# A change to a kernel

A Trainium2 kernel in raw Bass. Each change is traced through the code before it is run; then its result is given, and at the end why.

## The inputs

From the reference program:

~~~python
kernel_name = 'mk_conv_attn_hybrid_d2_conv_nhwc128_r4_824e5c'
~~~

The reference program's inputs, by name, type and shape:

~~~text
x: float32 [16, 16, 16, 32]
L0_conv_w_qkv: float32 [32, 384]
L0_conv_w_out: float32 [128, 32]
L0_conv_b_out: float32 [32]
L0_conv_g_ln: float32 [32]
L0_conv_b_ln: float32 [32]
L1_attn_Wq: float32 [32, 32]
L1_attn_Wk: float32 [32, 32]
L1_attn_Wv: float32 [32, 32]
L1_ffn_W: float32 [32, 32]
L1_ffn_V: float32 [32, 32]
L1_ffn_gamma: float32 [32]
L1_ffn_beta: float32 [32]
~~~

## The kernel

This version passes the check below. Parts that the changes do not touch are left out, as marked.

~~~python
from contextlib import ExitStack
import numpy as np
import concourse.bass as bass
from concourse import mybir
ALU = mybir.AluOpType
ACT = mybir.ActivationFunctionType
F32 = mybir.dt.float32
BF16 = mybir.dt.bfloat16
I32 = mybir.dt.int32
AX_X = mybir.AxisListType.X
P = 128
def conv_attn_rnn(nc, x, w_qkv, w_out, b_out, g_ln, b_ln, w_q, w_k, w_v, w_ffn, v_ffn, gamma, beta, out):
    B, HH, WW, C = x.shape
    T = HH * WW
    G = P // C
    R = B // G
    HALVES = T // P
    HEADS = w_out.shape[0] // C
    TW = HALVES * P
# ... lines 20 to 25 left out
    assert (P, G, R, HALVES, HEADS) == (128, 4, 4, 2, 4)
    STRIDE = 4
    CHUNKS = T // STRIDE
    WARM = 11
# ... lines 30 to 36 left out
    with ExitStack() as ctx:
        def sb(name, shape, dt=F32):
            return ctx.enter_context(nc.sbuf_tensor(name, shape, dt))
        def sem(name):
            return ctx.enter_context(nc.semaphore(name))
        pair = [ctx.enter_context(nc.psum_tensor(f"pair{i}", [P, 2, 512], F32)) for i in range(2)]
        bank = [pair[i // 2][:, i % 2] for i in range(4)]
# ... lines 44 to 53 left out
        wout_bd = sb("wout_bd", [P, HEADS, C])
        wv_t = sb("wv_t", [P, 2, 2, C])
        proj = sb("proj", [P, HEADS, 4 * C + 2])
# ... lines 57 to 67 left out
        score_bd = sb("score_bd", [P, P])
        table_in = sb("table_in", [P, 1])
        idle_b = sb("idle_b", [P, P], BF16)
        ident = sb("ident", [P, P])
        ident_b = sb("ident_b", [P, P], BF16)
        perm = sb("perm", [P, STRIDE, P // STRIDE])
        rep_id = sb("rep_id", [C, G, C])
        negid_b = sb("negid_b", [P, P], BF16)
        mask_sum = sb("mask_sum", [P, P + 1])
        blockmask = mask_sum[:, 0:P].rearrange("p (h c) -> p h c", h=HEADS)
# ... lines 78 to 83 stand in the diff
        sel_s = sb("sel_s", [P, HALVES, P], BF16)
        mask_ts = sb("mask_ts", [P, P], BF16)
        mask_st = sb("mask_st", [P, P], BF16)
        gn_stats = sb("gn_stats", [P, R, 6])
        gn_mv = sb("gn_mv", [P, R, 2])
        gn_log = sb("gn_log", [P, R])
        gn_rs = sb("gn_rs", [P, R])
        xnT = sb("xnT", [P, R, TW])
        xnT_b = sb("xnT_b", [P, R, TW], BF16)
        xn1 = sb("xn1", [P, R, HALVES, G, 2 * C])
# ... lines 94 to 100 left out
        qsum_r = sb("qsum_r", [P, R, G, HALVES * HEADS])
        z4 = sb("z4", [P, R, G * HALVES, HEADS * C])
# ... lines 103 to 106 left out
        ln_mean = sb("ln_mean", [P, 3, R, G * HALVES])
# ... lines 108 to 111 left out
        t1 = sb("t1", [P, R, G * HALVES, C])
        tc = sb("tc", [P, 2, R, G * HALVES, C])
        tn = sb("tn", [P, R, HALVES, G, C])
        tn2 = sb("tn2", [P, R, HALVES, P + 1])
        tnT = sb("tnT", [P, R, TW])
        tnT_b = sb("tnT_b", [P, R, TW], BF16)
        uT = sb("uT", [P, R, TW])
        uT_b = sb("uT_b", [P, R, TW], BF16)
        v1 = sb("v1", [P, R, HALVES, G, 2 * C])
        smax_b = sb("smax_b", [P, R, G, C], BF16)
        sshift = sb("sshift", [P, R, P], BF16)
# ... lines 123 to 129 stand in the diff
        moments = sb("moments", [P, P + 1])
        w_all = sb("w_all", [P, P])
        products = sb("products", [P, G, C])
        bn_sc = sb("bn_sc", [P, 8])
        vsum = sb("vsum", [P, 2])
        wxn = sb("wxn", [P, STRIDE, R, CHUNKS])
        ys = sb("ys", [P, STRIDE, R, CHUNKS])
        warm = sb("warm", [P, WARM, R, CHUNKS + LEAD])
        resid = eqk[:, 0, 0:CHAINS, :].rearrange("p n (m g c) -> p n m g c", m=STRIDE, g=G)
        out_tok = sb("out_tok", [P, G, CHAINS, STRIDE, C])
# ... lines 140 to 156 left out
        s_const = sem("s_const")
# ... lines 158 to 184 left out
        s_gramS = sem("s_gramS")
        s_ctx = sem("s_ctx")
        s_ctxS = sem("s_ctxS")
        s_out = sem("s_out")
        s_z4 = sem("s_z4")
        s_z = sem("s_z")
        s_t1 = sem("s_t1")
        s_sqin = [sem(f"s_sqin{n}") for n in range(3)]
        s_sq = [sem(f"s_sq{n}") for n in range(3)]
        s_ve = [sem(f"s_ve{n}") for n in range(3)]
# ... lines 195 to 200 stand in the diff
        s_tn_l = sem("s_tn_l")
        s_tn = [sem(f"s_tn{n}") for n in range(2)]
        s_T = sem("s_T")
        s_tnT = sem("s_tnT")
        s_tnTb = sem("s_tnTb")
        s_u = sem("s_u")
        s_uT = sem("s_uT")
        s_uTb = sem("s_uTb")
        s_v1 = sem("s_v1")
        s_maxB = sem("s_maxB")
# ... lines 211 to 214 left out
        s_expB = sem("s_expB")
        s_pv = sem("s_pv")
        s_pvT = sem("s_pvT")
        s_pvk = sem("s_pvk")
        s_attn = sem("s_attn")
        s_T2 = sem("s_T2")
        s_tn2T = sem("s_tn2T")
        s_wx = sem("s_wx")
        s_wxS = sem("s_wxS")
# ... lines 224 to 232 left out
        s_full = sem("s_full")
# ... lines 234 to 244 left out
        s_mm = sem("s_mm")
        s_state = sem("s_state")
        s_kept = sem("s_kept")
        def place(s):
            at = (s - WARM) // STRIDE
            return (s - WARM) % STRIDE, at, max(0, -at)
        def step_by_step(engine):
            engine.wait_ge(s_flag, 1)
            return engine.If(engine.value_load(again[0:1, 0:1], min_val=0, max_val=P) > 0)
        xbank = [bank[4], bank[5], bank[6], bank[5]]
# ... lines 255 to 262 stand in the diff
            return parts[s][:, c, 0:RPC * CHUNKS].rearrange("p (r j) -> p r j", r=RPC)[:, :, 0:CHUNKS - place(s)[2]]
        def turned(m):
            return (opair, parts[WARM + 1], opair, parts[WARM + 2])[m][:, :, 0:P]
        def heads_of(r):
            return z4[:, r].rearrange("p k n -> p (k n)").rearrange("p (i f n) -> p i f n", i=2, f=2)
        def neg_bank(r):
            return bank[7] if r == 0 else bank[5]
        by_chunk = out.rearrange("(g c f) q (j m) k -> g (f q j) c m k", g=G, c=CHAINS, m=STRIDE)
        def store(engine, gs, ms, n):
            engine.wait_ge(s_fin, n)
# ... lines 273 to 276 left out
        def _(sp):
            def load(r):
                for h in range(HALVES):
                    sp.dma_start(x_tok[:, h, r],
# ... lines 281 to 283 left out
            sp.dma_start(w_raw[:, 0:3 * P], w_qkv).then_inc(s_wraw, 16)
            load(1)
            load(2)
            sp.dma_start(wout_sb[:], w_out).then_inc(s_wout, 16)
            sp.dma_start(brow[:], b_out.partition_broadcast(P)).then_inc(s_wout, 16)
            load(3)
            sp.dma_start(gln_bc[:], g_ln.partition_broadcast(P)).then_inc(s_lnp, 16)
            sp.dma_start(bln_bc[:], b_ln.partition_broadcast(P)).then_inc(s_lnp, 16)
            for n, w in enumerate((w_q, w_k, w_v, w_ffn, v_ffn)):
                sp.dma_start(w_raw[:, 3 * P + n * C:3 * P + (n + 1) * C], w).then_inc(s_wsmall, 16)
            for n, w in enumerate((gamma, beta)):
# ... lines 295 to 304 stand in the diff
                                 t2[:, r, h * G:(h + 1) * G].rearrange("p g c -> p (g c)")).then_inc(s_res[r // RPC], 16)
            residual_out(0)
            residual_out(1)
            residual_out(2)
            residual_out(3)
            store(sp, slice(0, G), slice(0, 2), 2)
            store(sp, slice(0, G // 2), slice(2, STRIDE), 5)
            with step_by_step(sp):
                store(sp, slice(0, G), slice(0, STRIDE), 9)
                sp.wait_ge(s_stored, 16 * (STORES + 1))
            sp.wait_ge(s_stored, 16 * STORES)
        @block.gpsimd
        def _(pool):
            count = [0]
            def link(ins):
                count[0] += 1
                ins.then_inc(s_pool, 1)
                pool.wait_ge(s_pool, count[0])
            def select(t, op, fill, base, pattern, mult=1):
                return pool.affine_select(out=t, in_=t, compare_op=op, fill=fill, base=base,
                                          pattern=pattern, channel_multiplier=mult)
            link(pool.memset(ident[:], 0.0))
# ... lines 327 to 332 stand in the diff
                link(select(blockmask[:], ALU.is_ge, 0.0, 0, [[-C, HEADS], [0, C]]))
                select(blockmask[:], ALU.is_ge, 0.0, C - 1, [[C, HEADS], [0, C]], -1).then_inc(s_const, 1)
            def gn_cast(r):
                pool.wait_ge(s_xnT, r + 1)
                pool.tensor_copy(xnT_b[:, r], xnT[:, r]).then_inc(s_xnTb, 1)
            def tnT_cast(r):
                pool.wait_ge(s_tnT, r + 1)
                pool.tensor_copy(tnT_b[:, r], tnT[:, r]).then_inc(s_tnTb, 1)
            def residual_bias(r):
                pool.wait_ge(s_lnp, 32)
                pool.wait_ge(s_x[r], 16 * HALVES)
                pool.tensor_tensor(xb[:, r].rearrange("p (h g) c -> p h g c", h=HALVES), x_tok[:, :, r],
                                   bln_bc[:, None, None, :].broadcast_to([P, HALVES, G, C]), ALU.add).then_inc(s_xb, 1)
            def permutation():
                link(pool.memset(perm[:], 0.0))
                select(perm[:], ALU.not_equal, 1.0, 0, [[-1, STRIDE], [-STRIDE, P // STRIDE]]).then_inc(s_perm, 1)
            def triangles():
                link(pool.memset(mask_ts[:], 0.0))
                link(select(mask_ts[:], ALU.is_ge, MASKED, 0, [[-1, P]]))
                link(pool.memset(mask_st[:], 0.0))
# ... lines 353 to 356 left out
            def averages():
                link(pool.memset(groupavg[:], 0.0))
                for g in range(G - 1):
                    link(select(groupavg[:], ALU.not_equal, 1.0 / G, -C * g, [[0, G], [-1, C]]))
                select(groupavg[:], ALU.not_equal, 1.0 / G, -C * (G - 1), [[0, G], [-1, C]]).then_inc(s_const, 1)
            def heads(r):
                pool.wait_ge(s_z4, 2 * (r + 1))
                w = heads_of(r)
                link(pool.tensor_tensor(w[:, :, 0], w[:, :, 0], w[:, :, 1], ALU.add))
                w = w[:, :, 0].rearrange("p i (h a n) -> p i h a n", h=HALVES, a=2)
                pool.tensor_tensor(z[:, r].rearrange("p (h i a) c -> p i h a c", h=HALVES, i=2),
                                   w[:, :, :, :, 0:C], w[:, :, :, :, C:2 * C], ALU.add).then_inc(s_z, 1)
            def scale_heads(r):
                pool.wait_ge(s_lnp, 32)
                pool.wait_ge(s_z, r + 1)
                link(pool.tensor_tensor(zg[:, r], z[:, r], gln_bc[:, None, :].broadcast_to([P, 8, C]), ALU.mult))
            def bc(t):
                return t[:, :, None].broadcast_to([P, G * HALVES, C])
            def residual_in(r):
                pool.wait_ge(s_xb, r + 1)
                pool.wait_ge(s_rs[0], r + 1)
                link(pool.tensor_tensor(zg[:, r], zg[:, r], bc(ln_rs[:, 0, r]), ALU.mult))
                pool.tensor_tensor(t1[:, r], zg[:, r], xb[:, r], ALU.add).then_inc(s_t1, 1)
# ... lines 380 to 385 stand in the diff
            def normalize_2(r):
                pool.wait_ge(s_ve[2], r + 1)
                link(pool.tensor_tensor(ln_rs[:, 2, r], ln_ve[:, 2, r], halfneg[:], ALU.pow))
                pool.tensor_tensor(tn2[:, r, :, 0:P].rearrange("p h (g c) -> p h g c", g=G),
                                   tc[:, 1, r].rearrange("p (h g) c -> p h g c", g=G),
                                   bc(ln_rs[:, 2, r]).rearrange("p (h g) c -> p h g c", g=G), ALU.mult).then_inc(s_tn[1], 1)
            gn_cast(1)
            block_diagonal()
            gn_cast(2)
# ... lines 395 to 413 left out
            tnT_cast(1)
            heads(3)
            scale_heads(3)
            residual_in(3)
            tnT_cast(2)
            tnT_cast(3)
            add_attention(0)
            center_2(0)
            normalize_2(0)
# ... lines 423 to 428 stand in the diff
            for c in range(CHAINS):
                rr = slice(c * RPC, (c + 1) * RPC)
                pool.wait_ge(s_y[c], STEPS)
                pool.tensor_tensor(diff[:, rr], warm[:, WARM - 1, rr, 1:CHUNKS], ys[:, STRIDE - 1, rr, 0:CHUNKS - 1],
                                   ALU.subtract).then_inc(s_diff, 1)
            with step_by_step(pool):
                with pool.Fori(0, CHUNKS) as j:
                    pool.wait_ge(s_state, (j + 1) * STRIDE + 1)
                    pool.tensor_copy(ys[:, :, :, bass.ds(j, 1)],
                                     state[:].rearrange("p r m -> p m r")[:, :, :, None]).then_inc(s_kept, 1)
        @block.scalar
        def _(act):
            def evac(dst, src, ready, n, done):
                act.wait_ge(ready, n)
                act.copy(dst, src).then_inc(done, 1)
            act.preload_act_table_set("natural_log_exp_and_others")
            def wqk_cast():
                evac(wqk4_b[:], bank[0][:, 0:2 * P], s_rep, 1, s_wqkb)
            def wqk_out():
                evac(wqk4[:], bank[0][:, 0:2 * P], s_rep, 1, s_wqk4)
            def sel_out_qk():
                act.wait_ge(s_rows32, 1)
                n = HALVES * HEADS
                act.copy(sel_q[:].rearrange("p h e c -> p (h e) c"), rows32[:, 0:n, None].broadcast_to([P, n, C]))
                act.copy(sel_k[:], rows32[:, n:n + 1].broadcast_to([P, P])).then_inc(s_sel, 1)
            def sel_out_s():
                act.wait_ge(s_rows32, 1)
                act.copy(sel_s[:], rows32[:, 0:HALVES, None].broadcast_to([P, HALVES, P])).then_inc(s_sel, 1)
# ... lines 457 to 468 left out
            def xn1_out(r):
                evac(xn1[:, r, :, :, 0:C], xbank[r][:, 0:256].rearrange("p (h g c) -> p h g c", h=2, g=G),
# ... lines 471 to 474 left out
            def square(n, src, r):
                if n == 2 and r >= 2:
                    act.wait_ge(s_sqin_l, r - 1)
# ... lines 478 to 483 left out
            def gram_out(r):
                evac(gram[:, r].rearrange("p b n -> p (b n)"), gbank[r][:, 0:2 * P], s_gram, r + 1, s_gramS)
            def tnT_out(r):
                evac(tnT[:, r], tbank[r][:, 0:TW], s_T, r + 1, s_tnT)
            def uTb_out(r):
                evac(uT_b[:, r], bank[4][:, 0:TW], s_u, r + 1, s_uTb)
            def uT_out(r):
                evac(uT[:, r], bank[4][:, 0:TW], s_u, r + 1, s_uT)
            def v1_out(r):
                evac(v1[:, r, :, :, 0:C], bank[4][:, 256:512].rearrange("p (h g c) -> p h g c", h=2, g=G),
# ... lines 494 to 499 stand in the diff
                    act.wait_ge(s_out, 2 * (r + 1))
                act.activation(probsT[:, r, g], bank[g][:, 0:3 * P], ACT.Exp).then_inc(s_expB, 1)
            def tn2T_out(r):
                evac(tn2T[:, r], wbank[r][:, 0:TW], s_T2, r + 1, s_tn2T)
            def ffn_out(r):
                evac(wxT[:, r], wbank[r][:, 0:TW], s_wx, r + 1, s_wxS)
            logs = [0]
            def rstd(n, r):
                act.wait_ge(s_ve[n], r + 1)
# ... lines 509 to 515 left out
            def all_out():
                evac(w_all[:], bank[1][:, 0:P], s_wall, 1, s_wallS)
# ... lines 518 to 521 left out
            def small4_out():
                evac(small4[:], bank[7][:, 0:5 * C + 2], s_rep, 2, s_small4)
# ... lines 524 to 592 left out
            values_out(0)
# ... lines 594 to 600 left out
            exp_b(2, 3)
            uT_out(3)
            v1_out(3)
            values_out(1)
            square_2(0)
            tn2T_out(0)
            exp_b(3, 0)
            exp_b(3, 1)
            exp_b(3, 2)
            exp_b(3, 3)
# ... lines 611 to 617 stand in the diff
            ffn_out(1)
            square_2(3)
            rstd(2, 3)
            all_out()
            sigmoid_table()
            tn2T_out(2)
            ffn_out(2)
            tn2T_out(3)
            ffn_out(3)
            for s in range(STEPS):
                m, at, j0 = place(s)
                for c in range(CHAINS):
                    rr = slice(c * RPC, (c + 1) * RPC)
                    dst = warm[:, s, rr, j0:CHUNKS] if s < WARM else ys[:, s - WARM, rr, :]
                    if s == 0:
# ... lines 633 to 635 left out
                        act.wait_ge(s_wxS, R)
# ... lines 637 to 652 left out
        def _(dve):
            count = [0]
            def link(ins):
                count[0] += 1
                ins.then_inc(s_dve, 1)
                dve.wait_ge(s_dve, count[0])
            dve.memset(idle_b[:], 1.0).then_inc(s_idle, 1)
# ... lines 660 to 669 left out
            dve.tensor_copy(ident_b[:], ident[:])
            link(dve.tensor_scalar(negid_b[:], ident[:], -1.0, None, ALU.mult))
            dve.tensor_reduce(rows32[:], ident[:].rearrange("p (g c) -> p c g", g=G), AX_X, ALU.max).then_inc(s_rows32, 1)
            def gn_stats_of(r):
                dve.wait_ge(s_xT, r + 1)
                link(dve.bn_stats(gn_stats[:, r], xbank[r][:, 0:TW]))
                dve.bn_aggr(gn_mv[:, r], gn_stats[:, r]).then_inc(s_gnve, 1)
            def gn_apply(r):
                dve.wait_ge(s_gnrs, r + 1)
                dve.tensor_scalar(xnT[:, r], xbank[r][:, 0:TW], gn_mv[:, r, 0:1], gn_rs[:, r:r + 1],
                                  ALU.subtract, ALU.mult).then_inc(s_xnT, 1)
            def weights_1():
                dve.wait_ge(s_const, 1)
                dve.wait_ge(s_wout, 32)
                link(dve.tensor_reduce(wout_sum[:], wout_sb[:], AX_X, ALU.add))
                link(dve.tensor_scalar(wout_sum[:], wout_sum[:], 1.0 / C, None, ALU.mult))
                link(dve.tensor_scalar(wout_c[:], wout_sb[:], wout_sum[:, 0:1], ATTN_SCALE, ALU.subtract, ALU.mult))
                dve.tensor_tensor(wout_bd[:], wout_c[:, None, :].broadcast_to([P, HEADS, C]), blockmask[:],
                                  ALU.mult).then_inc(s_wprep, 1)
            def bias_rows():
                dve.wait_ge(s_const, 1)
                dve.wait_ge(s_wout, 32)
                for b in range(2):
                    dve.tensor_tensor(ctxo[:, b, :, 2 * C:2 * C + 2],
                                      blockmask[:, 0:2, 0:1].rearrange("p h o -> p o h").broadcast_to([P, G, 2]),
                                      blockmask[:, 2:4, 0:1].rearrange("p h o -> p o h").broadcast_to([P, G, 2]), ALU.add)
                link(dve.tensor_reduce(bsum[:], brow[:], AX_X, ALU.add))
                link(dve.tensor_scalar(bsum[:], bsum[:], 1.0 / C, None, ALU.mult))
                for a in range(2):
                    at = 2 * C * a + C
                    dve.tensor_scalar(proj[at:at + 1, 0, 2 * C * a:2 * C * a + C], brow[at:at + 1, :], bsum[at:at + 1, 0:1],
                                      None, ALU.subtract)
                    ins = dve.memset(proj[at:at + 1, :, 4 * C + a:4 * C + a + 1], 1.0)
                ins.then_inc(s_brow, 1)
            def weights_2():
                dve.wait_ge(s_wpe, 1)
                dve.tensor_copy(wv_t[:, :, 0, :], bank[7][:, None, 0:C].broadcast_to([P, 2, C])).then_inc(s_wev, 1)
            def weights_3():
                dve.wait_ge(s_wpe, 2)
                for a in range(2):
                    for f in range(2):
                        at = 2 * C * a + C * f
                        ins = dve.tensor_copy(proj[2 * C * a:2 * C * a + C, f::2, at:at + C],
                                              bank[7][2 * C * a:2 * C * a + C, 0:P].rearrange("p (e c) -> p e c", e=HEADS)[:, f::2])
                ins.then_inc(s_wev, 1)
            def weights_4():
                dve.wait_ge(s_small4, 1)
                dve.tensor_tensor(small_bd[:], small4[:, 0:5 * C].rearrange("p (n c) -> p n c", n=5)[:, :, None, :]
                                  .broadcast_to([P, 5, G, C]), blockmask[:, None].broadcast_to([P, 5, G, C]),
                                  ALU.mult).then_inc(s_wprep, 1)
            def recurrence_start():
                dve.wait_ge(s_small4, 1)
                link(dve.tensor_reduce(vsum[:, 0:1], small4[:, 4 * C:5 * C], AX_X, ALU.add))
                dve.scalar_tensor_tensor(out=vsum[:, 1:2], in0=vsum[:, 0:1], scalar=FIRST, in1=bet4,
                                         op0=ALU.mult, op1=ALU.add)
                dve.memset(warm[:, :, :, 0:LEAD], 0.0).then_inc(s_rows, 1)
            def max_a(r, i):
                dve.wait_ge(s_maxA, r * G + 2 * i + 2)
                dve.tensor_reduce(max_b16[:, r, 2 * i:2 * i + 2, 0:HALVES * HEADS],
                                  pair[i][:, :, 0:256].rearrange("p g (n d) -> p g n d", d=C), AX_X, ALU.max)
                dve.tensor_reduce(max_b16[:, r, 2 * i:2 * i + 2, HALVES * HEADS], pair[i][:, :, 256:512],
# ... lines 731 to 734 left out
            def contexts(r):
# ... lines 736 to 740 left out
                link(dve.reciprocal(rk, m[:, :, 4 * C:4 * C + 2]))
                dve.tensor_tensor(ctxo[:, r % 2, :, 0:2 * C].rearrange("p (b a) n -> p b a n", b=2),
                                  m[:, :, 0:4 * C].rearrange("p b (a n) -> p b a n", a=2),
                                  rk[:, :, :, None].broadcast_to([P, 2, 2, 2 * C]), ALU.mult).then_inc(s_ctxS, 1)
            def heads(r, i):
# ... lines 746 to 748 left out
                link(dve.reciprocal(rq, o[:, :, :, 2 * C:2 * C + 2]))
                dve.tensor_tensor(heads_of(r)[:, i].rearrange("p f (k s c) -> p f k s c", k=4, s=2),
                                  o[:, :, :, 0:2 * C].rearrange("p f k (s c) -> p f k s c", s=2),
                                  rq[:, :, :, :, None].broadcast_to([P, 2, 4, 2, C]), ALU.mult).then_inc(s_z4, 1)
            def bc(t):
                return t[:, :, None].broadcast_to([P, G * HALVES, C])
            def variance(n, r):
                dve.wait_ge(s_sq[n], r + 1)
                ins = dve.tensor_reduce(ln_sum[:, n, r], sq[:, n % 2, r], AX_X, ALU.add)
                if n == 2 and r < 2:
                    link(ins)
                    ins = dve.tensor_scalar(ln_ve[:, n, r], ln_sum[:, n, r], 1.0 / C, EPS, ALU.mult, ALU.add)
                ins.then_inc(s_ve[n], 1)
            def mean(n, src, r):
                link(dve.tensor_reduce(ln_mean[:, n, r], src[:, r], AX_X, ALU.add))
                return dve.tensor_scalar(ln_mean[:, n, r], ln_mean[:, n, r], 1.0 / C, None, ALU.mult)
            def center(n, src, r, done):
                link(dve.tensor_reduce(ln_mean[:, n, r], src[:, r], AX_X, ALU.add))
                dve.scalar_tensor_tensor(out=tc[:, n - 1, r], in0=bc(ln_mean[:, n, r]), scalar=-1.0 / C, in1=src[:, r],
                                         op0=ALU.mult, op1=ALU.add).then_inc(done, 1)
            def normalize(n, r):
                if n == 2:
                    dve.wait_ge(s_rs_l, r - 1)
                    dve.tensor_tensor(tn2[:, r, :, 0:P].rearrange("p h (g c) -> p h g c", g=G),
                                      tc[:, 1, r].rearrange("p (h g) c -> p h g c", g=G),
                                      bc(ln_rs[:, 2, r]).rearrange("p (h g) c -> p h g c", g=G), ALU.mult).then_inc(s_tn_l, 1)
                else:
                    dve.wait_ge(s_rs[n], r + 1)
                    dve.tensor_tensor(tn[:, r].rearrange("p h g c -> p (h g) c"), tc[:, 0, r],
                                      bc(ln_rs[:, 1, r]), ALU.mult).then_inc(s_tn[0], 1)
            def gain(r):
                dve.wait_ge(s_t1, r + 1)
                center(1, t1, r, s_sqin[1])
            def max_b(r, i):
                dve.wait_ge(s_maxB, r * G + 2 * i + 2)
                dve.tensor_reduce(smax_b[:, r, 2 * i:2 * i + 2, 0], pair[i][:, :, 0:P], AX_X, ALU.max)
                dve.tensor_reduce(smax_b[:, r, 2 * i:2 * i + 2, 1], pair[i][:, :, P:3 * P],
                                  AX_X, ALU.max).then_inc(s_redB, 1)
# ... lines 787 to 802 stand in the diff
            def moments_out():
                dve.wait_ge(s_gram2, 1)
                dve.tensor_tensor(moments[:], bank[0][:, 0:P + 1], mask_sum[:], ALU.mult).then_inc(s_moments, 1)
            gn_stats_of(0)
            gn_apply(0)
            gn_stats_of(1)
            gn_apply(1)
            gn_stats_of(2)
            max_a(0, 0)
            max_a(0, 1)
            weights_2()
            gn_apply(2)
# ... lines 815 to 820 stand in the diff
            max_a(1, 0)
            max_a(1, 1)
            weights_4()
            shift_a(1)
            recurrence_start()
            contexts(0)
            heads(0, 0)
            max_a(2, 0)
            max_a(2, 1)
            shift_a(2)
# ... lines 831 to 865 left out
            shift_b(2)
            attend(0)
            variance(1, 3)
            normalize(1, 3)
            mean_2(0)
            max_b(3, 0)
            max_b(3, 1)
            shift_b(3)
            attend(1)
# ... lines 875 to 886 stand in the diff
            normalize(2, 3)
            moments_out()
            dve.wait_ge(s_bnp, 1)
            link(dve.tensor_scalar(bn_sc[:, 2:3], bank[7][:, P:P + 1], -1.0 / ROWS, None, ALU.mult))
            dve.scalar_tensor_tensor(out=products[:], in0=bank[7][:, 0:P].rearrange("p (g c) -> p g c", g=G), scalar=1.0,
                                     in1=small4[:, 3 * C:4 * C][:, None, :].broadcast_to([P, G, C]),
                                     op0=ALU.mult, op1=ALU.mult, accum_out=bn_sc[:, 1:2])
            link(dve.tensor_scalar(bn_sc[:, 3:4], bank[7][:, P:P + 1], bn_sc[:, 2:3], ROWS * EPS, ALU.mult, ALU.add))
            dve.tensor_tensor(bn_sc[:, 0:1], bn_sc[:, 1:2], bn_sc[:, 3:4], ALU.add).then_inc(s_bnve, 1)
            dve.wait_ge(s_bnrs, 1)
            link(dve.scalar_tensor_tensor(out=bn_sc[:, 4:5], in0=bn_sc[:, 5:6], scalar=ROWS ** 0.5, in1=gam4,
                                          op0=ALU.mult, op1=ALU.mult))
            dve.scalar_tensor_tensor(out=bn_sc[:, 7:8], in0=bn_sc[:, 4:5], scalar=bn_sc[:, 2:3], in1=vsum[:, 1:2],
                                     op0=ALU.mult, op1=ALU.add).then_inc(s_bnsc, 1)
            dve.scalar_tensor_tensor(out=bn_sc[:, 6:7], in0=bn_sc[:, 4:5], scalar=bn_sc[:, 2:3], in1=bet4,
                                     op0=ALU.mult, op1=ALU.add).then_inc(s_bnsc, 1)
            dve.wait_ge(s_bnsc, 2)
            dve.wait_ge(s_wxS, R)
            def seed(s):
# ... lines 906 to 908 left out
                dve.tensor_scalar(parts[s][:, :, 0:RPC * CHUNKS].rearrange("p c (r h j) -> p c r h j", r=RPC, h=HALVES),
                                  wxT[:].rearrange("p (c r) (h m j) -> p m c r h j", c=CHAINS, h=HALVES, m=STRIDE)
                                  [:, place(s)[0]], bn_sc[:, 4:5], bn_sc[:, 6:7], ALU.mult, ALU.add).then_inc(s_seed, 1)
            dve.wait_ge(s_full, 1)
# ... lines 913 to 916 left out
            def residual(m, c, ready):
                dve.wait_ge(s_yT, ready)
                return dve.tensor_tensor(out_tok[:, :, c, m].rearrange("p g c k -> p c g k"), turned(m)[:, c].rearrange("p c (g k) -> p c g k", g=G),
                                         resid[:, c, m], ALU.add)
# ... lines 921 to 929 left out
            link(dve.tensor_reduce(worst[:, 0:1], diff[:].rearrange("p r j -> p (r j)"), AX_X, ALU.max,
# ... lines 931 to 934 left out
            with step_by_step(dve):
                for m in range(STRIDE):
                    ins = dve.tensor_scalar(wxn[:, m].rearrange("p r (h j) -> p r h j", h=HALVES),
                                            wxT[:].rearrange("p r (h m j) -> p m r h j", h=HALVES, m=STRIDE)[:, m],
                                            bn_sc[:, 4:5], bn_sc[:, 6:7], ALU.mult, ALU.add)
# ... lines 940 to 944 left out
        def _(pe):
            def rows(t, g):
                return t[C * g:C * (g + 1)]
            def awake(at):
                pe.matmul(bank[at][:], idle_b[:], idle_b[:, 0:1].broadcast_to([P, 512]), start=True, stop=True)
            rep = rep_id[:].rearrange("p g c -> p (g c)")
            def x_in(r):
# ... lines 952 to 956 left out
                for h in range(HALVES):
                    ins = pe.transpose(xbank[r][:, h * P:(h + 1) * P], x_tok[:, h, r].rearrange("p g c -> p (g c)"),
                                       ident[:])
                ins.then_inc(s_xT, 1)
            def x_back(r):
                pe.wait_ge(s_xnT, r + 1)
                for h in range(HALVES):
                    ins = pe.transpose(xbank[r][:, h * P:(h + 1) * P], xnT[:, r, h * P:(h + 1) * P], ident[:])
# ... lines 965 to 968 left out
            def value_weights():
                pe.wait_ge(s_wraw, 16)
                pe.wait_ge(s_ident, 2)
                pe.transpose(bank[7][:, 0:C], w_raw[:, 2 * P:3 * P], ident[0:C, 0:C]).then_inc(s_wpe, 1)
# ... lines 973 to 982 left out
            def small_blocks():
# ... lines 984 to 986 left out
                for n in range(3):
                    ins = pe.transpose(bank[7][:, (n + 1) * P:(n + 2) * P], bd[2 + n], ident[:])
# ... lines 989 to 1026 left out
            def shifts_a(r, i):
# ... lines 1028 to 1035 left out
                for g in gs:
                    pe.matmul(bank[g][:, 256:512].rearrange("p (h n) -> p h n", h=HALVES), rows(sel_k, g)[:],
                              rows(ashift, g)[:, r, None, :].broadcast_to([C, HALVES, P]),
# ... lines 1039 to 1055 left out
            def contexts(r):
# ... lines 1057 to 1061 left out
                for b in range(2):
                    for e in range(HEADS):
# ... lines 1064 to 1066 left out
            def outs(r, i):
# ... lines 1068 to 1076 left out
                for a in range(2):
                    for h in range(HALVES):
                        for f in range(2):
                            at = slice(2 * C * f, 2 * C * (f + 1))
                            ins = pe.matmul(opair[:, f, n * (2 * h + a):n * (2 * h + a + 1)],
                                            eqk[at, r, 2 * i + a, h * P:(h + 1) * P], ctxo[at, r % 2, 2 * i + a, :],
                                            start=True, stop=True)
                ins.then_inc(s_out, 1)
            def turn(r):
# ... lines 1086 to 1094 left out
                for h in range(HALVES):
                    ins = pe.transpose(tbank[r][:, h * P:(h + 1) * P], tn[:, r, h].rearrange("p g c -> p (g c)"),
                                       ident[:])
                ins.then_inc(s_T, 1)
            def project(r):
                if r:
                    pe.wait_ge(s_v1, r)
                pe.wait_ge(s_tnT, r + 1)
                pe.matmul(bank[4][:, 0:TW], score_bd[:], tnT[:, r], start=True, stop=True)
# ... lines 1104 to 1107 left out
            def max_b(r, i):
# ... lines 1109 to 1113 left out
                if r:
                    pe.wait_ge(s_expB, (r - 1) * G + gs[1] + 1)
# ... lines 1116 to 1138 left out
            def scores(r, i):
# ... lines 1140 to 1142 left out
                for ks in range(HALVES):
                    for g in gs:
                        pe.matmul(bank[g][:, 256 * ks:256 * ks + TW - ks * P], rows(tnT, g)[:, r, ks * P:(ks + 1) * P],
                                  rows(uT, g)[:, r, ks * P:TW], start=(ks == 0), stop=True,
                                  skip_group_check=(ks == 1))
            def masks(r, i):
                for g in (2 * i, 2 * i + 1):
                    for ks in range(HALVES):
                        pe.matmul(bank[g][:, 256 * ks:256 * ks + P], ident_b[:], mask_st[:],
                                  start=False, stop=True, skip_group_check=True)
            def shifts_b(r, i):
# ... lines 1154 to 1157 left out
                for ks in range(HALVES):
                    for qs in range(ks, HALVES):
                        at = 256 * ks + (qs - ks) * P
                        for g in gs:
                            ins = pe.matmul(bank[g][:, at:at + P], rows(sel_s, g)[:, qs], rows(sshift, g)[:, r],
                                            start=False, stop=True, skip_group_check=True)
                            if ks == HALVES - 1:
                                ins.then_inc(s_st, 1)
            def values(r, b):
                if r == 0:
                    pe.wait_ge(s_pad, 1)
                    pe.wait_ge(s_z4, 2 * R)
                elif r < 3:
                    pe.wait_ge(s_attn, r)
# ... lines 1172 to 1190 stand in the diff
                    pe.wait_ge(s_tn[1], r + 1)
                else:
                    pe.wait_ge(s_tn_l, r - 1)
                if r == 0:
# ... lines 1195 to 1203 stand in the diff
                ins.then_inc(s_T2, 1)
            def ffn_all():
                pe.wait_ge(s_wts, 1)
                pe.wait_ge(s_const, 2)
                pe.wait_ge(s_expB, R * G)
                pe.matmul(bank[1][:, 0:P], groupavg[:].rearrange("p g c -> p (g c)"), wT_bd, start=True,
                          stop=True).then_inc(s_wall, 1)
            def gram_2(r):
                if r < 2:
                    pe.wait_ge(s_tn[1], r + 1)
                else:
                    pe.wait_ge(s_tn_l, r - 1)
                if r == 0:
                    pe.wait_ge(s_expB, R * G)
                for h in range(HALVES):
                    ins = pe.matmul(bank[0][:, 0:P + 1], tn2[:, r, h, 0:P], tn2[:, r, h, :],
                                    start=(r == 0 and h == 0), stop=(r == R - 1 and h == HALVES - 1))
                if r == R - 1:
                    ins.then_inc(s_gram2, 1)
            def ffn_moments():
                pe.wait_ge(s_moments, 1)
                pe.wait_ge(s_wallS, 1)
                pe.matmul(bank[7][:, 0:P + 1], w_all[:], moments[:], start=True, stop=True).then_inc(s_bnp, 1)
            def ffn(r):
                pe.wait_ge(s_tn2T, r + 1)
                pe.matmul(wbank[r][:, 0:TW], wT_bd, tn2T[:, r], start=True, stop=True).then_inc(s_wx, 1)
            pe.wait_ge(s_idle, 1)
            awake(7)
            awake(7)
            awake(7)
            awake(7)
            awake(7)
            awake(7)
# ... lines 1237 to 1259 stand in the diff
            keys(0, 0)
            x_in(3)
            keys(0, 1)
            shifts_a(0, 0)
            shifts_a(0, 1)
            projection()
            max_a(1, 0)
            max_a(1, 1)
            x_back(3)
            small_rows()
# ... lines 1270 to 1343 left out
            values_back(0)
# ... lines 1345 to 1357 left out
            values_back(1)
            scores(3, 0)
            masks(3, 0)
            neg_b(3)
            scores(3, 1)
            masks(3, 1)
            turn_2(0)
            shifts_b(3, 0)
            shifts_b(3, 1)
            values(2, 0)
            ffn(0)
            values(2, 1)
# ... lines 1370 to 1397 stand in the diff
                j0 = place(s)[2]
                for c in range(CHAINS):
                    rr = slice(c * RPC, (c + 1) * RPC)
                    src = warm[:, s - 1, rr, j0:CHUNKS] if s <= WARM else ys[:, s - 1 - WARM, rr, :]
                    pe.wait_ge(s_y[c], s)
                    if c == 0:
                        pe.wait_ge(s_seed, s)
                    pe.matmul(part(c, s), vT_bd, src, start=False, stop=True,
                              skip_group_check=True).then_inc(s_pre[c], 1)
                if s > WARM:
# ... lines 1408 to 1417 left out
            with step_by_step(pe):
                pe.wait_ge(s_wxn, 1)
                with pe.Fori(0, CHUNKS) as j:
                    for m in range(STRIDE):
                        pe.matmul(bank[m % 4][:, 0:R], ident[:], wxn[:, m, :, bass.ds(j, 1)], start=True, stop=False)
# ... lines 1423 to 1449 left out
~~~

## The check

Each version is built for the chip and then run in the instruction-level simulator with its race detector on. The run must end, and the outputs must be finite and agree with the reference within bounds. A version can fail by a data race, a semaphore race, a deadlock, NaN or inf, wrong values, a read of memory that it has not written, or a refusal by the build. The simulator fills memory that was never written with NaN and refuses most reads of bytes that still belong to an earlier tile.

## Change 1, to the kernel above

~~~diff
--- before.py
+++ after.py
@@ -78,6 +78,7 @@
         groupavg = sb("groupavg", [P, G, C])
         ones_f = sb("ones_f", [P, 1])
         halfneg = sb("halfneg", [P, 8])
+        inv_c = sb("inv_c", [P, 8])
         rows32 = sb("rows32", [P, C], BF16)
         sel_q = sb("sel_q", [P, HALVES, HEADS, C], BF16)
         sel_k = sb("sel_k", [P, P], BF16)
@@ -123,7 +124,10 @@
         probsT = eqk[:, :, :, 0:3 * P]
         pvT = z4[:].rearrange("p r k c -> p r (k c)")[:, :, 0:2 * TW].rearrange("p r (b t) -> p r b t", b=2)
         psum_r = sb("psum_r", [P, R, G * HALVES])
-        attn = sb("attn", [P, R, G * HALVES, C])
+        attn = sb("attn", [P, 2, G * HALVES, C])
+        attn_c = sb("attn_c", [P, 2, G * HALVES, C + 2])
+        mean_c = sb("mean_c", [P, 2, G * HALVES])
+        centre = sb("centre", [P, HEADS, C])
         t2 = sb("t2", [P, R, G * HALVES, C])
         tn2T = sb("tn2T", [P, R, TW])
         wxT = sb("wxT", [P, R, TW])
@@ -195,6 +199,7 @@
         s_rs = [sem(f"s_rs{n}") for n in range(3)]
         s_log = sem("s_log")
         s_t2 = sem("s_t2")
+        s_centre = sem("s_centre")
         s_mean = sem("s_mean")
         s_sqin_l = sem("s_sqin_l")
         s_rs_l = sem("s_rs_l")
@@ -255,8 +260,9 @@
         assert R == 4
         tbank = [bank[4], bank[5], bank[6], bank[6]]
         gbank = [bank[4], bank[4], bank[4], bank[5]]
-        vbank = [bank[7], bank[7], bank[7], bank[5]]
-        wbank = [bank[6], bank[4], bank[6], bank[4]]
+        vbank = [bank[7], bank[7], bank[7]]
+        vhalf = [bank[5], bank[4]]
+        wbank = [bank[6], bank[7], bank[2], bank[3]]
         parts = [(pair[0], pair[1], mid_pair)[s % 3] for s in range(STEPS)]
         vote_bank = parts[STEPS - 1][:, 0]
         def part(c, s):
@@ -295,10 +301,7 @@
                 at = 3 * P + 5 * C + n
                 sp.dma_start(w_raw[:, at:at + 1], w.rearrange("(c a) -> c a", a=1)).then_inc(s_wsmall, 16)
             def residual_out(r):
-                if r < 2:
-                    sp.wait_ge(s_t2, r + 1)
-                else:
-                    sp.wait_ge(s_sqin_l, r - 1)
+                sp.wait_ge(s_t2, r + 1)
                 for h in range(HALVES):
                     at = (r % RPC) * CHUNKS + h * (CHUNKS // 2)
                     sp.dma_start(resid[at:at + CHUNKS // 2, r // RPC].rearrange("j m g c -> j m (g c)"),
@@ -327,6 +330,7 @@
             select(ident[:], ALU.not_equal, 1.0, 0, [[-1, P]]).then_inc(s_ident, 1)
             link(pool.memset(rep_id[:], 0.0))
             select(rep_id[:], ALU.not_equal, 1.0, 0, [[0, G], [-1, C]]).then_inc(s_ident, 1)
+            pool.memset(inv_c[:], 1.0 / C)
             link(pool.memset(halfneg[:], -0.5))
             def block_diagonal():
                 link(pool.memset(mask_sum[:], 1.0))
@@ -380,6 +384,11 @@
             def add_attention(r):
                 pool.wait_ge(s_attn, r + 1)
                 pool.tensor_tensor(t2[:, r], attn[:, r], t1[:, r], ALU.add).then_inc(s_t2, 1)
+            def add_mean(r):
+                pool.wait_ge(s_sqin_l, r - 1)
+                link(pool.tensor_tensor(mean_c[:, r - 2], ln_mean[:, 1, r], inv_c[:], ALU.mult))
+                link(pool.tensor_tensor(mean_c[:, r - 2], mean_c[:, r - 2], attn_c[:, r - 2, :, C + 1], ALU.add))
+                pool.tensor_tensor(t2[:, r], tc[:, 1, r], bc(mean_c[:, r - 2]), ALU.add).then_inc(s_t2, 1)
             def center_2(r):
                 pool.wait_ge(s_mean, r + 1)
                 pool.tensor_tensor(tc[:, 1, r], t2[:, r], bc(ln_mean[:, 2, r]), ALU.subtract).then_inc(s_sqin[2], 1)
@@ -423,6 +432,8 @@
             add_attention(1)
             center_2(1)
             normalize_2(1)
+            add_mean(2)
+            add_mean(3)
             pool.wait_ge(s_bnve, 1)
             pool.tensor_tensor(bn_sc[:, 5:6], bn_sc[:, 0:1], halfneg[:, 0:1], ALU.pow).then_inc(s_bnrs, 1)
             pool.memset(state[:, :, 0:STRIDE - 1], 0.0).then_inc(s_kept, 1)
@@ -494,6 +505,8 @@
                      s_u, r + 1, s_v1)
             def values_out(r):
                 evac(pvT[:, r], vbank[r][:].rearrange("p (b t) -> p b t", b=2), s_pv, 2 * (r + 1), s_pvT)
+            def half_out(b):
+                evac(pvT[:, R - 1, b], vhalf[b][:, 0:TW], s_pv, 2 * R - 1 + b, s_pvT)
             def exp_b(r, g):
                 act.wait_ge(s_st, r * G + g + 1)
                 if g == 0:
@@ -611,7 +624,8 @@
             ffn_out(0)
             values_out(2)
             square_2(1)
-            values_out(3)
+            half_out(0)
+            half_out(1)
             square_2(2)
             tn2T_out(1)
             rstd(2, 2)
@@ -787,16 +801,41 @@
             def shift_b(r):
                 dve.wait_ge(s_negB, r + 1)
                 dve.tensor_copy(sshift[:, r], bank[5 if r else 7][:, 0:P]).then_inc(s_shB, 1)
+            def centring():
+                dve.wait_ge(s_const, 1)
+                id4 = ident[:].rearrange("p (h c) -> p h c", h=HEADS)
+                dve.scalar_tensor_tensor(out=centre[:, 0::2], in0=blockmask[:, 0::2], scalar=-1.0 / C, in1=id4[:, 0::2],
+                                         op0=ALU.mult, op1=ALU.add)
+                link(dve.tensor_copy(centre[:, 1::2], id4[:, 1::2]))
+                dve.tensor_scalar(centre[:, 1::2, 1:2], blockmask[:, 0::2, 0:1], 1.0 / C, None, ALU.mult).then_inc(s_centre, 1)
             def attend(r):
                 dve.wait_ge(s_pvk, r + 1)
                 pv = vbank[r][:].rearrange("p (k n) -> p k n", n=2 * C)
                 link(dve.reciprocal(psum_r[:, r], pv[:, :, C]))
-                dve.tensor_tensor(attn[:, r], pv[:, :, 0:C], bc(psum_r[:, r]), ALU.mult).then_inc(s_attn, 1)
-            def add_attention(r):
+                if r < 2:
+                    dve.tensor_tensor(attn[:, r], pv[:, :, 0:C], bc(psum_r[:, r]), ALU.mult).then_inc(s_attn, 1)
+                else:
+                    dve.tensor_tensor(attn_c[:, r - 2], pv[:, :, 0:C + 2],
+                                      psum_r[:, r, :, None].broadcast_to([P, G * HALVES, C + 2]), ALU.mult).then_inc(s_attn, 1)
+            def attend_half(b):
+                dve.wait_ge(s_pvk, R + b)
+                r = R - 1
+                pv = vhalf[b][:, 0:TW].rearrange("p (h a n) -> p h a n", h=HALVES, a=2)
+                rp = psum_r[:, r].rearrange("p (h b a) -> p b h a", h=HALVES, b=2)[:, b]
+                link(dve.reciprocal(rp, pv[:, :, :, C]))
+                dve.tensor_tensor(attn_c[:, r - 2].rearrange("p (h b a) n -> p b h a n", h=HALVES, b=2)[:, b],
+                                  pv[:, :, :, 0:C + 2], rp[:, :, :, None].broadcast_to([P, HALVES, 2, C + 2]),
+                                  ALU.mult).then_inc(s_attn, 1)
+            def gain_2(r):
                 dve.wait_ge(s_attn, r + 1)
-                link(dve.tensor_tensor(t2[:, r], attn[:, r], t1[:, r], ALU.add))
-            def gain_2(r):
-                center(2, t2, r, s_sqin_l)
+                dve.tensor_tensor(tc[:, 1, r], attn_c[:, r - 2, :, 0:C], tc[:, 0, r], ALU.add).then_inc(s_sqin_l, 1)
+            def gain_half(b):
+                r = R - 1
+                dve.wait_ge(s_attn, R + b)
+                by_half = lambda t: t.rearrange("p (h b a) n -> p b h a n", h=HALVES, b=2)[:, b]
+                ins = dve.tensor_tensor(by_half(tc[:, 1, r]), by_half(attn_c[:, r - 2, :, 0:C]), by_half(tc[:, 0, r]), ALU.add)
+                if b:
+                    ins.then_inc(s_sqin_l, 1)
             def mean_2(r):
                 dve.wait_ge(s_t2, r + 1)
                 mean(2, t2, r).then_inc(s_mean, 1)
@@ -815,6 +854,7 @@
             shift_a(0)
             gn_stats_of(3)
             weights_1()
+            centring()
             bias_rows()
             gn_apply(3)
             weights_3()
@@ -875,12 +915,12 @@
             variance(2, 0)
             mean_2(1)
             attend(2)
-            add_attention(2)
             gain_2(2)
             variance(2, 1)
-            attend(3)
-            add_attention(3)
-            gain_2(3)
+            attend_half(0)
+            gain_half(0)
+            attend_half(1)
+            gain_half(1)
             variance(2, 2)
             normalize(2, 2)
             variance(2, 3)
@@ -1172,19 +1212,33 @@
                 else:
                     pe.wait_ge(s_shB, R)
                 pe.wait_ge(s_v1, r + 1)
+                to = vbank[r][:, b * TW:(b + 1) * TW] if r < R - 1 else vhalf[b][:, 0:TW]
                 for g in (2 * b, 2 * b + 1):
                     pe.wait_ge(s_expB, r * G + g + 1)
                     for ks in range(HALVES):
-                        ins = pe.matmul(vbank[r][64 * (g % 2):64 * (g % 2) + 64, b * TW + ks * P:(b + 1) * TW],
+                        ins = pe.matmul(to[64 * (g % 2):64 * (g % 2) + 64, ks * P:TW],
                                         v1[:, r, ks, g, :], probsT[:, r, g, 256 * ks:TW + ks * P],
                                         start=(ks == 0), stop=(ks == 1))
                 ins.then_inc(s_pv, 1)
             def values_back(r):
                 pe.wait_ge(s_pvT, r + 1)
+                if r == 2:
+                    pe.wait_ge(s_centre, 1)
                 for h in range(HALVES):
                     for b in range(2):
-                        ins = pe.transpose(vbank[r][:, (2 * h + b) * P:(2 * h + b + 1) * P],
-                                           pvT[:, r, b, h * P:(h + 1) * P], ident[:])
+                        to, at = vbank[r][:, (2 * h + b) * P:(2 * h + b + 1) * P], pvT[:, r, b, h * P:(h + 1) * P]
+                        if r < 2:
+                            ins = pe.transpose(to, at, ident[:])
+                        else:
+                            ins = pe.matmul(to, at, centre[:].rearrange("p h c -> p (h c)"), start=True, stop=True)
+                ins.then_inc(s_pvk, 1)
+            def half_back(b):
+                pe.wait_ge(s_pvT, R + b)
+                if b == 0:
+                    pe.wait_ge(s_centre, 1)
+                for h in range(HALVES):
+                    ins = pe.matmul(vhalf[b][:, h * P:(h + 1) * P], pvT[:, R - 1, b, h * P:(h + 1) * P],
+                                    centre[:].rearrange("p h c -> p (h c)"), start=True, stop=True)
                 ins.then_inc(s_pvk, 1)
             def turn_2(r):
                 if r < 2:
@@ -1195,9 +1249,9 @@
                     pe.wait_ge(s_perm, 1)
                     pe.wait_ge(s_tnT, R)
                 elif r == 1:
-                    pe.wait_ge(s_v1, R)
+                    pe.wait_ge(s_attn, R - 1)
                 else:
-                    pe.wait_ge(s_wxS, r - 1)
+                    pe.wait_ge(s_expB, R * G)
                 for h in range(HALVES):
                     ins = pe.transpose(wbank[r][:, h * P:(h + 1) * P], tn2[:, r, h, 0:P],
                                        perm[:].rearrange("p m j -> p (m j)"))
@@ -1237,23 +1291,14 @@
             x_in(0)
             qk_weights()
             x_in(1)
-            awake(7)
             x_in(2)
-            awake(7)
-            awake(7)
             x_back(0)
             max_a(0, 0)
             max_a(0, 1)
             x_back(1)
-            awake(7)
-            awake(7)
             value_weights()
             pe.wait_ge(s_xn1, 1)
-            awake(4)
-            awake(4)
             queries(0, 0)
-            awake(4)
-            awake(4)
             queries(0, 1)
             neg_a(0)
             x_back(2)
@@ -1370,28 +1415,25 @@
             values(3, 0)
             values_back(2)
             values(3, 1)
-            values_back(3)
+            half_back(0)
+            half_back(1)
             turn_2(1)
             ffn(1)
-            awake(3)
-            awake(3)
             ffn_all()
             gram_2(0)
             gram_2(1)
             gram_2(2)
             turn_2(2)
-            awake(3)
             ffn(2)
             gram_2(3)
             turn_2(3)
-            awake(3)
             ffn_moments()
             ffn(3)
-            awake(3)
-            for at in (0, 1, 2, 3, 5):
+            for at in (0, 1, 4, 5):
                 awake(at)
             pe.wait_ge(s_wxS, R)
-            pe.matmul(bank[4][:], idle_b[:], idle_b[:, 0:1].broadcast_to([P, 512]), start=True, stop=True).then_inc(s_full, 1)
+            awake(2)
+            pe.matmul(bank[3][:], idle_b[:], idle_b[:, 0:1].broadcast_to([P, 512]), start=True, stop=True).then_inc(s_full, 1)
             def back(m, c):
                 return pe.transpose(turned(m)[:, c], ys[:, m, c * RPC:(c + 1) * RPC].rearrange("p r j -> p (r j)"), ident[:])
             for s in range(1, STEPS):
~~~

### Trace

1. Hunks in order.
- Buffers: `inv_c [P,8]`, `attn` cut from R to 2 slots, `attn_c [P,2,8,C+2]`, `mean_c`, `centre [P,4,32]`.
- Semaphore `s_centre`.
- Banks: `vbank` has three entries (bank 7), `vhalf` is banks 5 and 4, `wbank` is 6, 7, 2, 3.
- SP: `residual_out` always waits `s_t2`.
- Pool: unlinked memset of `inv_c`; `add_mean(2)`, `add_mean(3)`.
- ACT: `half_out(0)`, `half_out(1)` replace `values_out(3)`.
- DVE: `centring`, split `attend`, `attend_half`, `gain_2`, `gain_half`; its `add_attention` goes.
- PE: `values` targets, `values_back(2)` as a matmul, `half_back`, two `turn_2` waits, fewer `awake` calls, a new closing order.

2. Space: +32 −2048 +2176 +64 +512 = +736 bytes per partition. Lines of the allocation are left out, so no total can be formed.

3. Algebra of `centre`. Even blocks are `ident - blockmask/C`. Odd blocks copy `ident`, then column 1 becomes `blockmask[:, 0::2, 0:1]/C`. pvT's 128 rows are (a, 64): 32 values, then the sum row at C, then padding. `matmul(to, at, centre)` gives at.T @ centre: columns 0..31 are values minus their mean, column 32 is the sum row, column 33 the values' mean. The padding row at C+1 has its identity entry overwritten, so it adds nothing there. The writer of v1's padding is left out, but `values` already reads all 64 columns after `s_pad`.

4. Do the later formulas match? `center(1, t1, r)` leaves `tc[:,0,r]` as t1 minus its mean, and `ln_mean[:,1,r]` as an undivided sum. `gain_2` adds centred attention, after division by the sum, to `tc[:,0,r]`, which is the centred t2. `add_mean` forms `ln_mean*inv_c + attn_c[..., C+1]` and adds it to `tc[:,1,r]`: t2 restored. `attn_c` column 33 is scaled by `psum_r` too, since `attend` covers 0:C+2.

5. Half indexing. `half_back(b)` puts h at columns h*128, inside which (a,n) is 2×64. `attend_half` views `(h a n)`, and `psum_r` and `attn_c` as `(h b a)`, index 4h+2b+a. The old layout (2h+b)*128+64a gives the same index. Shapes are [P,2,2,34] on output and inputs, with one PSUM input in each op. In `values`, ks=1 writes 128:256 of `to` from probs 256:384, 128 columns each.

6. Counts.
- `s_pv`: r=3 gives 7 and 8; `half_out(b)` waits 2R−1+b = 7, 8.
- `s_pvT`: 3 after `values_out(2)`, then 4, 5; `half_back(b)` waits 4, 5.
- `s_pvk`: 3, then 4, 5; `attend_half` waits 4, 5.
- `s_attn`: 1, 2, 3, 4, 5; `gain_2(2)` waits 3, `gain_half` 4 and 5.
- `s_sqin_l`: 1 from `gain_2(2)`, 2 from `gain_half(1)`; `add_mean` and the square wait 1, 2.
- `s_t2`: 1, 2 from `add_attention`, 3, 4 from `add_mean`, all Pool; `residual_out(r)` waits r+1.
No count is met by a different increment.

7. Bank 5 and bank 4 under `values(3, b)`. Bank 5 was last read by `shift_b(3)`; `wait_ge(s_shB, R)` covers it. Bank 4 was read by `uT_out(3)` and then `v1_out(3)` on ACT; `wait_ge(s_v1, r + 1)` is 4, and ACT is strict FIFO by the Trainium skill's PSUM page. `half_back(b)` overwrites only after `half_out(b)`. While ACT or DVE reads one half's bank, PE is in the other.

8. Bank 7 as `wbank[1]`. `attend(2)` reads it; `turn_2(1)` waits `s_attn` R−1 = 3, which is that op. Could `ffn_moments` collide with `ffn_out(1)`? It waits `s_wallS`, and `all_out` follows `ffn_out(1)` on ACT. That orders them.

9. Banks 2 and 3. `turn_2(2)` waits `s_expB` 16, after every exp. `turn_2(3)` follows on PE. ACT reads bank 2 in `tn2T_out(2)` and `ffn_out(2)`; PE then uses bank 3, a different bank. `awake(2)` and the bank 3 matmul come after `wait_ge(s_wxS, R)`.

10. `awake(4)` and `awake(5)` come before that wait. DVE's last reads are `attend_half(1)` and `attend_half(0)`. PE has passed `gram_2(2)`, which waits `s_tn_l` 1 from `normalize(2, 2)`, later on DVE's in-order queue. Banks 0 and 1 are freed by `s_moments` and `s_wallS`. All six banks 0 to 5 are filled before `s_full`, since it sits on the last matmul and matmuls complete in program order.

11. Cycle check. ACT: `values_out(2)`, `square_2(1)`, `half_out(0)`, `half_out(1)`, `square_2(2)`, `tn2T_out(1)`, `rstd(2,2)`. PE: `values_back(2)`, `values(3,1)`, both `half_back`, `turn_2(1)`. `square_2(1)` needs Pool's `center_2(1)`, from `mean_2(1)`, ahead of `attend(2)` on DVE. `turn_2(1)` needs `normalize_2(1)`, from `variance(2,1)`, which needs `square_2(1)` only. `attend_half(0)` follows `variance(2,1)` and needs `half_back(0)`. `ffn(2)` needs `tn2T_out(2)`, behind `rstd(2,3)` and `all_out`, whose inputs do not depend on `ffn(2)`. Pool's `add_mean(3)` precedes `s_bnve` and needs only `gain_half(1)`. No cycle.

12. Unlinked writes. `pool.memset(inv_c[:])` has no increment; is it ordered with `add_mean`? The following `link(pool.memset(halfneg[:]...))` completes only when each core has finished it, and each core runs in order on its own partitions, so `inv_c` has landed. In `centring` the copy is linked before the column is overwritten; `s_centre` fires after both earlier writes on the FIFO. `gain_half(0)` is covered by the increment on `gain_half(1)`. In `add_mean` both reused results pass through `link`.

13. Dropped `awake` calls carry no increments; `pe.wait_ge(s_xn1, 1)` stays. Fewer warming matmuls leave data alone, and the six banks used with `start=False` are set at the end. `vbank[3]`, `attn[:, 2:]` and DVE's `add_attention` have no remaining printed user. `square_2`'s body is left out; it previously consumed `tc[:,1,r]` behind the same `s_sqin_l` count.

14. Weighing: nothing fails in the printed lines. The riskiest new access is the write of bank 4 by `values(3, 1)` with its later `awake(4)`; `pe.wait_ge(s_v1, r + 1)` closes the first and the `s_tn_l` wait in `gram_2(2)` the second. The forecast is a pass, with unseen aliases and space as the remaining doubt.

Verdict before the run: it passes the check (chance of passing: 85 in 100).

### Result

The version passed the check.

## Why change 1 passed

A near version failed with a data race:

~~~text
PsumBankConflict: PSUM bank conflict (core 0): Activation READ(pair1) and the earlier PE WRITE(pair1) both use PSUM bank 3, partitions 0-31, and nothing orders them: the earlier instruction is PE instruction #604 and engine Activation is only synchronized with PE instructions through #600.
Prior Instruction I-1905 :  PE Matmult out=[dt.float32@pair1_set+512:[[1024, 128], [1, 512]]] in=[dt.bfloat16@idle_b_set:[[128, 128], [0, 512]], dt.bfloat16@idle_b_set:[[128, 128], [1, 128]]] start_tensor_calc=True stop_tensor_calc=True tile_size=(128, 128) tile_position=(0, 0) 
[cut]
~~~

From that version to this one:

~~~diff
--- before.py
+++ after.py
@@ -1277,5 +1277,4 @@
             def ffn_moments():
                 pe.wait_ge(s_moments, 1)
-                pe.wait_ge(s_wxS, 2)
                 pe.wait_ge(s_wallS, 1)
                 pe.matmul(bank[7][:, 0:P + 1], w_all[:], moments[:], start=True, stop=True).then_inc(s_bnp, 1)
@@ -1431,8 +1430,9 @@
             ffn_moments()
             ffn(3)
-            for at in (0, 1, 2, 3, 5):
+            for at in (0, 1, 4, 5):
                 awake(at)
             pe.wait_ge(s_wxS, R)
-            pe.matmul(bank[4][:], idle_b[:], idle_b[:, 0:1].broadcast_to([P, 512]), start=True, stop=True).then_inc(s_full, 1)
+            awake(2)
+            pe.matmul(bank[3][:], idle_b[:], idle_b[:, 0:1].broadcast_to([P, 512]), start=True, stop=True).then_inc(s_full, 1)
             def back(m, c):
                 return pe.transpose(turned(m)[:, c], ys[:, m, c * RPC:(c + 1) * RPC].rearrange("p r j -> p (r j)"), ident[:])
~~~

The tightest place is PSUM bank 3 at the end of the PE queue. `wbank` is now `[bank[6], bank[7], bank[2], bank[3]]`, so `tn2T_out(3)` and `ffn_out(3)` read bank 3 on ACT, while PE must also fill bank 3 for `s_full`.

In this version `awake(2)` and the `bank[3]` matmul stand after `pe.wait_ge(s_wxS, R)`. That count reaches 4 only when `ffn_out(3)` has finished. The fills ahead of the wait touch only banks 0, 1, 4 and 5, whose readers are already done.

The near version looped over `(0, 1, 2, 3, 5)` before that wait. The message names an `idle_b` matmul into `pair1_set+512`, which is bank 3, as PE #604, with ACT synchronized only through #600. Counting back over the fills of banks 3, 2, 1 and 0 makes #600 `ffn(3)`, so the ACT read is likely `ffn_out(3)`, whose only wait is on `s_wx`.

The deciding rule is from the Trainium skill's PSUM page: two engines on one bank and quadrant must be ordered by a semaphore. The message applies it. Before the change `wbank` used only banks 6 and 4, and bank 4 was the one filled after the wait. A chip run is not run.

The trace in hindsight. The forecast was right. Step 9 decided it: it places both `awake(2)` and the bank 3 matmul after `wait_ge(s_wxS, R)`, the order that the near version lacked. Step 14 ranks bank 4 as riskiest, whereas the nearby failure was in bank 3, already closed in step 9. Recounted: +736 bytes, `s_pv` 7 and 8, `s_attn` up to 5, `s_expB` 16. The last sentence of step 7 is too strong: `attend_half(1)` reads bank 4 after `half_back(1)`, when PE goes on to `turn_2(1)` in bank 7 and not to bank 5; that PE stays out of the bank being read still holds, and that is enough. The space total in step 2, v1's padding in step 3 and the body of `square_2` in step 13 rested on left-out lines; the pass settles these for the simulator and the build only.

To carry over. When a change moves an evacuated PSUM result to another bank, list every later PE write to that bank, dummy warming or bit-setting matmuls included, and check that each follows a wait that covers the last evacuation.
